# A change to a kernel

A Trainium2 kernel in raw Bass. Each change is traced through the code before it is run; then its result is given, and at the end why.

## The inputs

From the reference program:

~~~python
kernel_name = 'mk_adaln_ffn_d1_seqx_r8_1f7107'
~~~

The reference program's inputs, by name, type and shape:

~~~text
x: float32 [32, 32, 256]
itok_B_1_198: int32 [32]
L0_cond_weights: float32 [200, 32, 32]
L0_ffn_gate_w: float32 [256, 8]
L0_ffn_w1: float32 [8, 256, 1024]
L0_ffn_b1: float32 [8, 1024]
L0_ffn_w2: float32 [8, 1024, 256]
L0_ffn_b2: float32 [8, 256]
L0_ffn_wd: float32 [8, 256, 32]
L0_ffn_wu: float32 [8, 32, 256]
L0_ffn_sw1: float32 [256, 1024]
L0_ffn_sb1: float32 [1024]
L0_ffn_sw2: float32 [1024, 256]
L0_ffn_sb2: float32 [256]
L0_ffn_swd: float32 [256, 32]
L0_ffn_swu: float32 [32, 256]
~~~

## The kernel

This version passes the check below. Parts that the changes do not touch are left out, as marked.

~~~python
from contextlib import ExitStack
import concourse.bass as bass
from concourse import mybir
F32 = mybir.dt.float32
F32R = mybir.dt.float32r
BF16 = mybir.dt.bfloat16
I32 = mybir.dt.int32
U32 = mybir.dt.uint32
ALU = mybir.AluOpType
ACT = mybir.ActivationFunctionType
AX_X = mybir.AxisListType.X
P = 128
B, C, D = 32, 32, 256
T = B * C
NT = T // P
SPT = P // C
E, K = 8, 2
H = 4 * D
RANK = 32
CAP = int(T * 1.25 / E)
SLOTS = K * CAP
SHARED_SCALE = 0.2
KD = D // P
NF = H // P
HT = NF + 1
HALF = T // 2
HTILES = HALF // P
QUARTER = HALF // 2
# ... lines 29 to 32 left out
VALUES = 5
ST = (SLOTS + P - 1) // P
ST_ROWS = [min(P, SLOTS - s * P) for s in range(ST)]
LEAST = K * T // E
TILES = [ST] * (E - 1) + [LEAST // P]
SCATTERS = sum(TILES)
CHUNKS = 4
LATE_LO = 1
# ... lines 41 to 57 stand in the diff
N_BIAS = N_BIAS1 + N_SBIAS1
LOW = 3 * RANK
LOW_GATE = LOW + 2 * E
def build(nc, x, itok, cond_w, gate_w, w1, b1, w2, b2, wd, wu, sw1, sb1, sw2, sb2, swd, swu, out, slot_rows, cond_rows):
    with ExitStack() as ctx:
        def sb(name, shape, dt=F32):
            return ctx.enter_context(nc.sbuf_tensor(name, shape, dt))
# ... lines 65 to 68 left out
        hid_ps = [bank(f"hid_ps{i}") for i in range(3)]
        y_ps = [bank(f"y_ps{i}") for i in range(2)]
        turn_ps = [bank(f"turn_ps{i}") for i in range(2)]
        row_ps = bank("row_ps")
        ident = sb("ident", [P, P])
        before = sb("before", [P, P], BF16)
        ones = sb("ones", [P, P], BF16)
# ... lines 76 to 81 left out
        rank_at = sb("rank_at", [P, E])
# ... lines 83 to 86 left out
        steps_down = sb("steps_down", [P, 2, E])
        rank_tok = sb("rank_tok", [P, NT, K])
        bias_s = sb("bias_s", [P, E, NF])
# ... lines 90 to 112 left out
        values = sb("values", [P, NT, K, VALUES], BF16)
        weight_rest = sb("weight_rest", [P, NT, K])
        token_at = sb("token_at", [P, E, ST])
        at_place = sb("at_place", [P, NT, K, P], BF16)
# ... lines 117 to 122 left out
        bias_rows = sb("bias_rows", [P, P])
        bias_t = sb("bias_t", [P, N_BIAS])
        less_high = sb("less_high", [P, 1])
# ... lines 126 to 132 stand in the diff
        base = sb("base", [P, NT, D])
        xct_h = sb("xct_h", [P, KD, T], F32R)
        xct_l = sb("xct_l", [P, KD, T], F32R)
        slot_in = [sb(f"slot_in{i}", [P, ST, D]) for i in range(2)]
        xs_h = sb("xs_h", [P, KD, SLOTS], F32R)
        xs_l = sb("xs_l", [P, KD, SLOTS], F32R)
        key_values = [sb(f"key_values{k}", [P, NT, VALUES, E * ST], BF16) for k in range(K)]
        low_gate_h, low_gate_l = [x[:, :, 0:LOW_GATE] for x in (xs_h, xs_l)]
        y_t = sb("y_t", [P, KD, SLOTS])
# ... lines 142 to 144 left out
        w1_raw = sb("w1_raw", [P, KD, H])
        wd_raw = sb("wd_raw", [P, KD, RANK])
        w2_raw = sb("w2_raw", [P, NF, D])
        wu_raw = sb("wu_raw", [P, D])
        w1_h = [sb(f"w1_h{i}", [P, KD, H], F32R) for i in range(2)]
# ... lines 150 to 155 left out
        gelu_f = sb("gelu_f", [P, 3, HALF])
        scores = base[0:2 * E, :, :].rearrange("p t f -> p (t f)")[:, 0:T]
        cond_t = gelu_f[0:C, :, :].rearrange("p r n -> p (r n)")[:, 0:C * B]
        hid_h = sb("hid_h", [P, NF, HALF], F32R)
        hid_l = sb("hid_l", [P, NF, HALF], F32R)
        low_s = sb("low_s", [P, HALF], F32R)
        low_last = xct_h[:, 0, 0:QUARTER]
# ... lines 163 to 166 left out
        w1_in = sem("w1_in")
# ... lines 168 to 171 left out
        w1b_in = sem("w1b_in")
# ... lines 173 to 186 left out
        rows_by_act = sem("rows_by_act")
        rows_by_dve = sem("rows_by_dve")
        xct_made = sem("xct_made")
# ... lines 190 to 208 left out
        rank_ready = sem("rank_ready")
# ... lines 210 to 215 left out
        w1_hi = sem("w1_hi")
# ... lines 217 to 224 left out
        hid_gelu = sem("hid_gelu")
        hid_split = sem("hid_split")
        low_last_gelu = sem("low_last_gelu")
# ... lines 228 to 235 left out
        slots_hi = sem("slots_hi")
# ... lines 237 to 239 left out
        slots_sided = sem("slots_sided")
        x_v = x.rearrange("b c f -> (b c) f").rearrange("(t p) f -> p t f", p=P)
# ... lines 242 to 248 stand in the diff
        sw2_v = sw2.rearrange("(t p) f -> p t f", p=P)
        x_rows = slot_rows.rearrange("a b -> (a b)")[0:T * D].rearrange("(t f) -> t f", f=D)
        x_rows_v = x_rows.rearrange("(t g c) f -> t c g f", g=SPT, c=C)
# ... lines 252 to 254 left out
        def hid_count(u, j):
            return u * HT + (j + 1) - (1 if u == LAST else 0)
        def turned_part(g):
            return cond_b[g * C:(g + 1) * C, :, 0:TURN_D], block_v[:, g, :, 0:TURN_D]
# ... lines 259 to 272 stand in the diff
            if v > 0:
                return wd_h[par][:, :, :, :], wd_l[par][:, :, :, :]
            return [w[:, :, 0:LOW].rearrange("p k (g r) -> p k g r", g=3) for w in (low_gate_h, low_gate_l)]
        def made_count(u, j):
            if u == 1 and j == 0:
                return 2
# ... lines 279 to 288 stand in the diff
        def held_by(u, j):
            tiles = [i for i in range(1 if u == LAST else 0, j) if hid_banks(u)[i] is hid_banks(u)[j]]
            return tiles[-1] if tiles else None
        rows_bank = [y_ps[0], y_ps[1], row_ps]
# ... lines 293 to 295 left out
        def y_before(v):
            return EARLY + sum(KD if e < ROWS_FROM else TILES[e] for e in range(v - 2))
        block = ctx.enter_context(nc.Block())
        @block.sync
        def _(sp):
            at_rank = {}
            def load_first(v):
# ... lines 303 to 310 left out
                for g in range(3):
                    sp.dma_start(wu_raw[g * RANK:(g + 1) * RANK, :], wu[e] if v <= E else swu).then_inc(wu_in, 16)
                sp.dma_start(wu_raw[LOW:LOW + 2, :],
                             (b2[e] if v <= E else sb2).partition_broadcast(2)).then_inc(wu_in, 16)
                sp.wait_ge(w1_lo, v * CHUNKS)
                sp.dma_start(w1_raw[:, :, :], w1_v[e] if v <= E else sw1_v).then_inc(w1_in, 16)
            def load_second(v):
                sp.wait_ge(w2_lo, v * CHUNKS)
# ... lines 319 to 325 left out
            sp.dma_start(w1_raw[:, :, 0:H // 2], sw1_v[:, :, 0:H // 2]).then_inc(w1_in, 16)
            sp.dma_start(w1_raw[:, :, H // 2:H], sw1_v[:, :, H // 2:H]).then_inc(w1b_in, 16)
            sp.dma_start(w2_raw[:, :, :], sw2_v).then_inc(w2_in, 16)
            for g in range(3):
                sp.dma_start(wu_raw[g * RANK:(g + 1) * RANK, :], swu).then_inc(wu_in, 16)
            sp.wait_ge(rows_zero, 1)
            sp.dma_start(wu_raw[LOW:LOW + 2, :], sb2.partition_broadcast(2)).then_inc(wu_in, 16)
            for h in range(2):
                sp.wait_ge(rows_by_act, (h + 1) * len(ROWS_ON_ACT))
                sp.wait_ge(rows_by_dve, (h + 1) * len(ROWS_ON_DVE))
                for t in range(HTILES):
                    sp.dma_start(x_rows_v[h * HTILES + t], token_row[t * C:(t + 1) * C, h * SPT:(h + 1) * SPT, :]).then_inc(
# ... lines 338 to 341 left out
            sp.dma_start(spare_v, empty_row[0:64, :].unsqueeze(1).to_broadcast([64, SLOTS // 64, D])).then_inc(spare_out, 16)
# ... lines 343 to 345 left out
            sp.dma_start(out_v[:, 0:HTILES, :], base[:, 0:HTILES, :]).then_inc(base_out, 16)
# ... lines 347 to 349 left out
            sp.dma_start(out_v[:, HTILES:EARLY, :], base[:, HTILES:EARLY, :]).then_inc(base_out, 16)
# ... lines 351 to 355 left out
            sp.dma_start(base[:, EARLY:NT, :], out_v[:, EARLY:NT, :]).then_inc(sums_back, 16)
            for t in range(EARLY, NT):
                cols = slice(0, D if t < NT - 1 else P)
                sp.wait_ge(base_done, t + 1)
                sp.dma_start(out_v[:, t, cols], base[:, t, cols]).then_inc(base_out, 16)
            sp.wait_ge(base_out, 16 * (4 + QTILES))
        @block.gpsimd
        def _(pool):
            pool.memset(ident[:, :], 0.0).then_inc(ident_made, 1)
            pool.wait_ge(ident_made, 1)
            pool.affine_select(out=ident[:, :], in_=ident[:, :], compare_op=ALU.not_equal, fill=1.0, base=0,
                               pattern=[[-1, P]], channel_multiplier=1).then_inc(ident_made, 1)
# ... lines 368 to 374 stand in the diff
                      allow_small_or_imprecise_dtypes=True).then_inc(consts, 1)
            pool.wait_ge(consts, 2)
            pool.affine_select(out=before[:, :], in_=ones[:, :], compare_op=ALU.is_gt, fill=0.0, base=0,
                               pattern=[[1, P]], channel_multiplier=-1).then_inc(consts, 1)
            pool.iota(place_number[:, :], pattern=[[1, P]], base=0, channel_multiplier=0,
                      allow_small_or_imprecise_dtypes=True).then_inc(consts, 1)
            pool.iota(tile_number[:, :, :, :], pattern=[[0, NT], [0, K], [1, ST]], base=0, channel_multiplier=0,
                      allow_small_or_imprecise_dtypes=True).then_inc(consts, 1)
            pool.iota(spare_row[:, :, :], pattern=[[0, E], [P, ST]], base=T + 1, channel_multiplier=1,
                      allow_small_or_imprecise_dtypes=True).then_inc(consts, 1)
            pool.iota(values[:, :, :, 0], pattern=[[0, NT], [0, K]], base=1, channel_multiplier=1,
                      allow_small_or_imprecise_dtypes=True).then_inc(consts, 1)
            pool.iota(values[:, :, :, 1], pattern=[[1, NT], [0, K]], base=0, channel_multiplier=0,
# ... lines 388 to 394 left out
            def wd_hi_part(v, par):
# ... lines 396 to 398 left out
                pool.tensor_copy(wd_pair(v, par)[0], wd_raw[:, :, :].unsqueeze(2).to_broadcast(
                    [P, KD, 3, RANK])).then_inc(wd_hi, 1)
# ... lines 401 to 414 left out
            def combine(e, par):
# ... lines 416 to 418 left out
                for i, s in enumerate(rows_tiles(e) if e >= ROWS_FROM else range(ST)):
# ... lines 420 to 422 left out
                    pool.indirect_dma_start(
                        out=out, out_offset=bass.IndirectOffsetOnAxis(ap=slot_tok[0:n, e, s:s + 1].bitcast(U32), axis=0),
# ... lines 425 to 427 left out
            pool.wait_ge(wd_hi, 1)
            pool.wait_ge(cond_turned, 1)
# ... lines 430 to 435 stand in the diff
                                 w2_raw[:, c * FT:(c + 1) * FT, :]).then_inc(w2_hi, 1)
            wu_hi_part(0, 0)
            ranks = [0]
            def rank(ins):
                ranks[0] += 1
                ins.then_inc(ranking, 1)
                pool.wait_ge(ranking, ranks[0])
            def rank_experts():
                pool.wait_ge(used_copied, 1)
                pool.wait_ge(consts, 12)
                rank(pool.tensor_scalar(count16[:, :, :], used_raw[:, :, :], float(CAP), float(E), ALU.min, ALU.mult))
# ... lines 447 to 453 left out
                rank(pool.tensor_tensor(rank_at[:, :], is_more[:, :, 0], is_more[:, :, 1], ALU.add))
                rank(pool.tensor_tensor(has_rank[:, :, :], rank_at[:, :].unsqueeze(1).to_broadcast([P, E, E]),
                                        row_of[:, :, :], ALU.subtract))
                rank(pool.tensor_scalar(has_rank[:, :, :], has_rank[:, :, :], 0.0, None, ALU.is_equal))
                rank(pool.tensor_tensor(is_more[:, :, :], has_rank[:, :, :], col_of[:, :, :], ALU.mult))
                rank(pool.tensor_tensor(is_more[:, :, 0:4], is_more[:, :, 0:4], is_more[:, :, 4:8], ALU.add))
# ... lines 460 to 468 stand in the diff
            pool.wait_ge(sources_known, 1)
            for h in range(2):
# ... lines 471 to 489 left out
        def _(act):
# ... lines 491 to 493 left out
            def w1_chunk(v, par, c):
                if c == 0:
                    act.wait_ge(w1_in, 16 * (v + 1))
                act.activation(w1_h[par][:, :, c * FC:(c + 1) * FC], w1_raw[:, :, c * FC:(c + 1) * FC],
                               ACT.Copy).then_inc(w1_hi, 1)
            def w2_chunk(v, par, c):
                if c == 0:
                    act.wait_ge(w2_in, 16 * (v + 1))
                    if v >= 2:
                        act.wait_ge(y_made, y_before(v))
                act.activation(w2_h[par][:, c * FT:(c + 1) * FT, :], w2_raw[:, c * FT:(c + 1) * FT, :],
                               ACT.Copy).then_inc(w2_hi, 1)
# ... lines 506 to 508 left out
            act.activation(low_gate_h[:, :, LOW:LOW + E], gate_raw[:, :, :], ACT.Copy).then_inc(gate_hi, 1)
            act.wait_ge(cond_turned, 1)
            for g in ON_ACT:
                act.activation(*turned_part(g), ACT.Copy).then_inc(blocks_act, 1)
            act.wait_ge(bias_turned, 1)
            act.activation(bias_t[:, :], hid_ps[0][:, 0:N_BIAS], ACT.Copy).then_inc(bias_ready, 1)
            def copy_rows(h):
                act.wait_ge(tokens_made, h + 1)
                for g in ROWS_ON_ACT:
                    act.activation(*row_part(h, g), ACT.Copy).then_inc(rows_by_act, 1)
            def xct_hi_half(h):
                for k in range(KD):
                    act.wait_ge(xct_made, h * KD + k + 1)
                    act.activation(half_tiles(xct_h[:, k, h * HALF:(h + 1) * HALF]), in_order(xct_ps[h][k]),
                                   ACT.Copy).then_inc(xct_hi, 1)
            def copy_scores(h):
                act.wait_ge(hid_made, made_count(h, 0))
                act.activation(scores[:, h * HALF:(h + 1) * HALF], hid_bank(h, 0)[LOW:LOW_GATE, :],
                               ACT.Copy).then_inc(scores_copied, 1)
            copy_rows(0)
# ... lines 529 to 563 stand in the diff
                        "p (k e) -> p k e", k=K), ACT.Copy).then_inc(used_copied, 1)
            act.wait_ge(centred, 1)
# ... lines 566 to 573 stand in the diff
                w1_chunk(1, 1, c)
            for c in range(CHUNKS):
# ... lines 576 to 591 stand in the diff
                    act.wait_ge(y_made, y_before(e + 2) + (m + 1))
                    act.activation(y_t[:, m, :], y_ps[m][:, 0:SLOTS], ACT.Copy).then_inc(y_copied, 1)
            for e in range(E):
                period(e, e % 2)
            for j in range(1, HT):
                gelu_tile(LAST, j, QUARTER, shared_bias)
            act.wait_ge(base_done, NT + 1)
            act.dma_start(out_v[:, NT - 1, P:D], base[:, NT - 1, P:D]).then_inc(base_out, 16)
        @block.vector
        def _(dve):
            dve.memset(warm_act[:, :], 0.0).then_inc(warm_set, 1)
            dve.memset(wu_raw[LOW:P, :], 0.0).then_inc(rows_zero, 1)
            dve.memset(less_high[:, :], 0.0)
            dve.memset(low_s[LOW:P, :].bitcast(F32), 0.0).then_inc(low_ready, 1)
# ... lines 606 to 608 left out
            dve.memset(low_s[LOW:LOW + 2, :].bitcast(F32), 1.0).then_inc(low_ready, 1)
            def w1_chunk(c, par, v):
                dve.wait_ge(w1_hi, v * CHUNKS + c + 1)
                cols = slice(c * FC, (c + 1) * FC)
                dve.tensor_tensor(w1_l[par][:, :, cols], w1_raw[:, :, cols], w1_h[par][:, :, cols].bitcast(F32),
                                  ALU.subtract).then_inc(w1_lo, 1)
            def w2_chunk(c, par, v):
                dve.wait_ge(w2_hi, v * CHUNKS + c + 1)
                rows = slice(c * FT, (c + 1) * FT)
                dve.tensor_tensor(w2_l[par][:, rows, :], w2_raw[:, rows, :], w2_h[par][:, rows, :].bitcast(F32),
                                  ALU.subtract).then_inc(w2_lo, 1)
            def wd_part(par, v):
                dve.wait_ge(wd_hi, v + 1)
                hi, lo = wd_pair(v, par)
                dve.tensor_tensor(lo, wd_raw[:, :, :].unsqueeze(2).to_broadcast([P, KD, 3, RANK]), hi.bitcast(F32),
                                  ALU.subtract).then_inc(wd_lo, 1)
            def wu_part(par, v):
                dve.wait_ge(wu_hi, v + 1)
                dve.wait_ge(low_ready, 2)
                dve.scalar_tensor_tensor(out=wu_s[par][:, :], in0=wu_s[par][:, :].bitcast(F32), scalar=less_high[:, 0:1],
                                         in1=wu_raw[:, :], op0=ALU.mult, op1=ALU.add).then_inc(wu_lo, 1)
            def split_tile(u, j, n):
# ... lines 631 to 640 stand in the diff
            dve.wait_ge(cond_spread, 1)
            for g in range(SPT):
                dve.tensor_copy(*spread_part(g)).then_inc(blocks_dve, 1)
            for h in range(2):
                dve.wait_ge(tokens_made, h + 1)
                for g in ROWS_ON_DVE:
                    dve.tensor_copy(*row_part(h, g)).then_inc(rows_by_dve, 1)
            dve.wait_ge(gate_in, 16)
            dve.wait_ge(gate_hi, 1)
            dve.memset(low_gate_l[:, :, LOW:LOW_GATE].bitcast(F32), 0.0)
            dve.tensor_tensor(low_gate_h[:, :, LOW + E:LOW_GATE], gate_raw[:, :, :],
                              low_gate_h[:, :, LOW:LOW + E].bitcast(F32), ALU.subtract).then_inc(gate_lo, 1)
            wd_part(0, 0)
            def xct_lo_half(h):
                for k in range(KD):
                    dve.wait_ge(xct_hi, h * KD + k + 1)
                    cols = slice(h * HALF, (h + 1) * HALF)
                    dve.tensor_tensor(half_tiles(xct_l[:, k, cols]), in_order(xct_ps[h][k]),
# ... lines 659 to 665 stand in the diff
                steps[0] += 1
                ins.then_inc(route, 1)
# ... lines 668 to 671 left out
            step(dve.tensor_reduce(logits[:, :, :], turn_ps[0][:, 0:NT * 2 * E].rearrange(
                "p (t part e) -> p t e part", t=NT, part=2), AX_X, ALU.add))
            def choose(k):
# ... lines 675 to 677 left out
                else:
                    step(dve.scalar_tensor_tensor(out=second[:, :, :], in0=chosen[:, :, 0, :], scalar=OUT_OF_REACH,
                                                  in1=logits[:, :, :], op0=ALU.mult, op1=ALU.add))
# ... lines 681 to 716 left out
            def compare_places(k):
                dve.tensor_tensor(at_place[:, :, k, :], place_of[:, :, k:k + 1].to_broadcast([P, NT, P]),
                                  place_number[:, :].unsqueeze(1).to_broadcast([P, NT, P]),
                                  ALU.is_equal).then_inc(at_place_made, 1)
            def key_tokens():
                dve.wait_ge(rank_ready, 1)
# ... lines 723 to 725 left out
                step(dve.tensor_tensor(picked[:, :, :, :], rank_tok[:, :, :].unsqueeze(3).to_broadcast([P, NT, K, E]),
                                       col_of[:, 0, :].unsqueeze(1).unsqueeze(1).to_broadcast([P, NT, K, E]), ALU.is_equal))
                step(dve.tensor_tensor(in_tile[:, :, :, :], tile_of[:, :, :].unsqueeze(3).to_broadcast([P, NT, K, ST]),
                                       tile_number[:, :, :, :], ALU.is_equal))
                for k in range(K):
                    ins = dve.tensor_tensor(keyed[:, :, k, :, :], picked[:, :, k, :].unsqueeze(3).to_broadcast([P, NT, E, ST]),
                                            in_tile[:, :, k, :].unsqueeze(2).to_broadcast([P, NT, E, ST]), ALU.mult)
                step(ins)
            def value_tokens():
                for k in range(K):
                    dve.tensor_tensor(key_values[k][:, :, :, :],
                                      keyed[:, :, k, :, :].rearrange("p t e s -> p t (e s)").unsqueeze(2).to_broadcast(
                                          [P, NT, VALUES, E * ST]),
# ... lines 739 to 745 stand in the diff
                n = ranks.stop - ranks.start
                dve.tensor_tensor(picks[:, ranks, :, :], bias_t[:, 0:N_BIAS1].rearrange("p (e f) -> p f e", e=E).unsqueeze(
                    1).to_broadcast([P, n, NF, E]), has_rank[:, ranks, :].unsqueeze(2).to_broadcast([P, n, NF, E]),
                    ALU.mult).then_inc(bias_picked, 1)
                dve.wait_ge(bias_picked, 1 + (ranks.start > 0))
# ... lines 751 to 757 stand in the diff
                dve.scalar_tensor_tensor(out=token_at[:, :, :], in0=turned[:, 1, :, :], scalar=float(P),
                                         in1=token_at[:, :, :], op0=ALU.mult, op1=ALU.add).then_inc(side_math, 1)
                dve.tensor_tensor(slot_w[:, :, :], slot_w[:, :, :], turned[:, 3, :, :], ALU.add).then_inc(side_math, 1)
                dve.wait_ge(side_math, 4)
                dve.tensor_scalar(slot_src[:, :, :], token_at[:, :, :], -1.0, 0.0, ALU.add, ALU.max).then_inc(sources_known, 1)
                dve.tensor_scalar(slot_free[:, :, :], token_at[:, :, :], 0.0, None, ALU.is_equal).then_inc(side_math, 1)
                dve.tensor_tensor(slot_w[:, :, :], slot_w[:, :, :], turned[:, 4, :, :], ALU.add)
                dve.wait_ge(side_math, 5)
                dve.tensor_tensor(slot_row[:, :, :], slot_free[:, :, :], spare_row[:, :, :], ALU.mult).then_inc(side_math, 1)
# ... lines 767 to 769 left out
            def shared_row(t):
                dve.wait_ge(y_made, t + 1)
# ... lines 772 to 780 stand in the diff
                    dve.wait_ge(combined, e * (16 * ST))
                dve.wait_ge(slots_sided, 1)
                for s in range(ST):
                    n = ST_ROWS[s]
                    dve.wait_ge(y_turned, e * ST + (1 if s == 0 else ST))
                    src = y_ps[0][0:n, 0:D] if s == 0 else row_ps[0:n, (s - 1) * D:s * D]
                    dve.tensor_scalar(y_row[0:n, s, :], src, slot_w[0:n, e, s:s + 1], None,
                                      ALU.mult).then_inc(y_weighted, 1)
            def weigh_made(e):
                dve.wait_ge(combined, e * (16 * ST))
                dve.wait_ge(slots_sided, 1)
                for i, s in enumerate(rows_tiles(e)):
                    n = ST_ROWS[s]
                    dve.wait_ge(y_made, y_before(e + 2) + (i + 1))
                    dve.tensor_scalar(y_row[0:n, s, :], rows_bank[s][0:n, 0:D], slot_w[0:n, e, s:s + 1], None,
                                      ALU.mult).then_inc(y_weighted, 1)
            choose(0)
            split_tile(0, 0, HALF)
            choose(1)
# ... lines 800 to 817 stand in the diff
            compare_places(1)
            shared_row(1)
            key_tokens()
            make_values()
            value_tokens()
            shared_row(2)
# ... lines 824 to 833 stand in the diff
                w1_chunk(c, 1, 1)
            w2_chunk(0, 1, 1)
            shared_row(HTILES)
            slots_lo_part(0)
            w2_chunk(1, 1, 1)
            shared_row(HTILES + 1)
            def low_of_last():
                dve.wait_ge(low_last_gelu, 1)
                lo = slice(2 * RANK, LOW)
                dve.tensor_tensor(low_last[lo, :], base[lo, NT - 1, :], low_last[lo, :].bitcast(F32),
                                  ALU.subtract).then_inc(low_last_made, 1)
                dve.memset(low_last[LOW:P, :].bitcast(F32), 0.0).then_inc(low_ready, 1)
                dve.wait_ge(low_ready, 3)
# ... lines 847 to 853 stand in the diff
                        low_of_last()
                    if rows and j == 3:
# ... lines 856 to 859 left out
                    if rows and 2 <= j < LATE_LO + 2:
                        w2_chunk(CHUNKS - LATE_LO - 2 + j, 1 - par, e + 1)
                for c in range(CHUNKS):
                    w1_chunk(c, par, e + 2)
# ... lines 864 to 876 left out
            def last_row(t):
                dve.wait_ge(y_made, y_before(LAST) + (t - EARLY + 1))
                dve.wait_ge(sums_back, 16)
                for cols in [slice(0, D)] if t < NT - 1 else [slice(k * P, (k + 1) * P) for k in range(KD)]:
                    dve.scalar_tensor_tensor(out=base[:, t, cols], in0=y_ps[t % 2][:, cols], scalar=SHARED_SCALE,
                                             in1=base[:, t, cols], op0=ALU.mult, op1=ALU.add).then_inc(base_done, 1)
            weigh_made(E - 1)
            for j in range(1, HT):
                split_tile(LAST, j, QUARTER)
                if j == 2:
                    w2_chunk(CHUNKS - 1, 1, E + 1)
# ... lines 888 to 890 left out
        def _(pe):
            def three(out_ap, l_h, l_l, r_h, r_l, start, stop):
                pe.matmul(out_ap, l_h, r_h, start=start, stop=False)
                pe.matmul(out_ap, l_h, r_l, start=False, stop=False)
                return pe.matmul(out_ap, l_l, r_h, start=False, stop=stop)
            pe.wait_ge(consts, 1)
            with pe.Fori(0, WARM_UP) as _:
                for _ in range(10):
                    pe.matmul(y_ps[0][:, 0:P], ones[:, :], ones[:, :], start=True, stop=True)
            pe.wait_ge(ident_made, 2)
            pe.wait_ge(cond_in, 16)
            for d in range(TURN_D, C):
                ins = pe.transpose(y_ps[1][0:C, (d - TURN_D) * B:(d - TURN_D + 1) * B], cond_dc[:, d, :], ident[0:B, 0:B])
            ins.then_inc(cond_spread, 1)
            pe.wait_ge(biases_in, 32)
            pe.transpose(hid_ps[0][:, 0:N_BIAS], bias_rows[0:N_BIAS, :], ident[0:N_BIAS, 0:N_BIAS]).then_inc(bias_turned, 1)
            for _ in range(WARM_ON):
                pe.matmul(y_ps[0][:, 0:P], ones[:, :], ones[:, :], start=True, stop=True)
            pe.wait_ge(blocks_dve, SPT)
            pe.wait_ge(blocks_act, len(ON_ACT))
            pe.wait_ge(blocks_pool, len(ON_POOL))
            for h in range(2):
# ... lines 913 to 915 left out
                for t in range(HTILES):
                    for g in range(SPT):
                        block = slice(g * C, (g + 1) * C)
                        ins = pe.matmul(tokens_ps[h][g][t * C:(t + 1) * C, 0:D],
                                        cond_b[block, h * HTILES + t, :], x_in[block, h * HTILES + t, :],
# ... lines 921 to 933 stand in the diff
                    ins = pe.transpose(turn_ps[0][:, t * 2 * E:(t + 1) * 2 * E], scores[:, t * P:(t + 1) * P],
                                       ident[0:2 * E, 0:2 * E])
                ins.then_inc(logits_made, 1)
            def count_before():
# ... lines 938 to 940 left out
                for s in range(NT, 0, -1):
                    pe.matmul(turn_ps[0][:, s * w:(NT + 1) * w], ones[:, :], flat[:, 0:(NT + 1 - s) * w],
                              start=(s == NT), stop=False, skip_group_check=True)
                ins = pe.matmul(turn_ps[0][:, 0:NT * w], before[:, :], flat, start=False, stop=True,
                                skip_group_check=True)
                ins.then_inc(pos_made, 1)
            def shared_low(h, x_h, x_l, cols, n):
# ... lines 948 to 953 left out
                for k in range(KD):
                    pe.wait_ge(xct_lo, h * KD + k + 1)
                    ins = pe.matmul(dst, low_gate_h[:, k, :], x_l[:, k, cols], start=False, stop=(k == KD - 1))
                ins.then_inc(hid_made, 1)
            def hidden(u, j, par, v, x_h, x_l, cols, n):
                if j > 0 and (j - 1) % FT == 0:
                    pe.wait_ge(w1_lo, v * CHUNKS + ((j - 1) // FT + 1))
# ... lines 961 to 964 left out
                elif held_by(u, j) is not None:
                    pe.wait_ge(hid_gelu, hid_count(u, held_by(u, j)))
                elif u == 1:
                    pe.wait_ge(hid_gelu, hid_count(0, HT - 1))
                m = P if j > 0 else LOW
                dst = hid_bank(u, j)[0:m, 0:n]
                for k in range(KD):
                    if j == 0:
                        l_h, l_l = (w[:, k, :, :].rearrange("p g r -> p (g r)") for w in (wd_h[par], wd_l[par]))
                    else:
                        l_h, l_l = (w[:, k, (j - 1) * P:j * P] for w in (w1_h[par], w1_l[par]))
                    ins = three(dst, l_h, l_l, x_h[:, k, cols], x_l[:, k, cols], k == 0, k == KD - 1)
                ins.then_inc(hid_made, 1)
            def shared_out(h, t, midway=lambda: None):
                n = h * HTILES + t
                if t == 0:
                    pe.wait_ge(wu_lo, 1)
                    pe.wait_ge(hid_split, h * HT + 1)
# ... lines 983 to 989 stand in the diff
                for f in range(NF):
                    if n == 0 and f % FT == 0:
# ... lines 992 to 994 left out
                    if t == 0:
                        pe.wait_ge(hid_split, h * HT + (f + 2))
                    ins = three(dst, hid_h[:, f, cols], hid_l[:, f, cols], w2_h[0][:, f, :], w2_l[0][:, f, :],
                                False, f == NF - 1)
                ins.then_inc(y_made, 1)
            def expert_out(e, m, par, size):
                v = e + 1
                if m == 0:
                    pe.wait_ge(w2_lo, v * CHUNKS + CHUNKS)
# ... lines 1004 to 1010 left out
                pe.wait_ge(hid_split, hid_count(e + 2, 0))
                pe.matmul(dst, wu_s[par][:, cols], low_s[:, 0:size], start=True, stop=False)
                for f in range(NF):
                    if m == 0:
                        pe.wait_ge(hid_split, hid_count(e + 2, f + 1))
                    ins = three(dst, w2_h[par][:, f, cols], w2_l[par][:, f, cols], hid_h[:, f, 0:size],
                                hid_l[:, f, 0:size], False, f == NF - 1)
                ins.then_inc(y_made, 1)
            def rows_out(e, par, size):
                v = e + 1
                pe.wait_ge(w2_lo, v * CHUNKS + CHUNKS)
                pe.wait_ge(wu_lo, v + 1)
                pe.wait_ge(y_weighted, e * ST)
                pe.wait_ge(hid_split, hid_count(e + 2, 0))
                tiles = [s for s in rows_tiles(e) if size > s * P]
                for s in tiles:
# ... lines 1027 to 1030 left out
                    for f in range(NF):
                        if s == tiles[0]:
                            pe.wait_ge(hid_split, hid_count(e + 2, f + 1))
                        ins = three(dst, hid_h[:, f, cols], hid_l[:, f, cols], w2_h[par][:, f, :], w2_l[par][:, f, :],
                                    False, f == NF - 1)
                    ins.then_inc(y_made, 1 + (TILES[e] - len(tiles) if s == tiles[0] else 0))
            def turn_slots(e, par, tiles):
                pe.wait_ge(slots_in[par], 16 * sum(TILES[par:e + 1:2]))
# ... lines 1039 to 1043 left out
                for k in range(KD):
                    if e > 0:
                        pe.wait_ge(hid_gelu, hid_count(e + 1, max(j for j in range(HT) if hid_bank(e + 1, j) is turn_ps[k])))
                    for s in range(tiles):
                        ins = pe.transpose(turn_ps[k][:, s * P:(s + 1) * P], slot_in[par][:, s, k * P:(k + 1) * P],
                                           ident[:, :])
                    ins.then_inc(slots_turned, 1)
            def turn_results(e):
# ... lines 1052 to 1054 left out
                for m in range(KD):
                    if m > 0:
                        pe.wait_ge(y_copied, e * KD + (m + 1))
                    for s in range(ST):
                        n = ST_ROWS[s]
                        dst = (y_ps[0][0:n, m * P:(m + 1) * P] if s == 0
                               else row_ps[0:n, (s - 1) * D + m * P:(s - 1) * D + (m + 1) * P])
                        ins = pe.transpose(dst, y_t[:, m, s * P:s * P + n], ident[:, :])
                        if m == KD - 1:
                            ins.then_inc(y_turned, 1)
            def map_slots():
                pe.wait_ge(keyed_made, K)
# ... lines 1067 to 1073 stand in the diff
            half_cols = [slice(h * HALF, (h + 1) * HALF) for h in range(2)]
            first_cols = [slice(0, HALF), slice(HALF, HALF + QUARTER)]
            hidden(0, 0, 0, 0, xct_h, xct_l, half_cols[0], HALF)
            hidden(1, 0, 0, 0, xct_h, xct_l, half_cols[1], HALF)
            for h in range(2):
                cols = first_cols[h]
                for j in range(1, HT):
# ... lines 1081 to 1085 left out
                    if h == 1 and j == MAP_AT:
# ... lines 1087 to 1093 left out
            def last_quarter():
                for j in range(1, HT):
                    hidden(LAST, j, 1, E + 1, xct_h, xct_l, slice(HALF + QUARTER, T), QUARTER)
                pe.wait_ge(w2_lo, (E + 2) * CHUNKS)
# ... lines 1098 to 1100 left out
                for t in range(QTILES):
# ... lines 1102 to 1104 left out
                    for f in range(NF):
                        if t == 0:
                            pe.wait_ge(hid_split, hid_count(LAST, f + 1))
                        ins = three(dst, hid_h[:, f, cols], hid_l[:, f, cols], w2_h[1][:, f, :], w2_l[1][:, f, :],
                                    False, f == NF - 1)
                    ins.then_inc(y_made, 1)
            def experts(sizes):
                for e, size in enumerate(sizes):
                    other = (e + 1) % 2
                    pe.wait_ge(slots_lo, (e + 1) * KD)
                    for j in range(HT):
                        hidden(e + 2, j, other, e + 1, xs_h, xs_l, slice(0, size), size)
                        if 0 < e <= ROWS_FROM and j == TURNED_AT:
                            turn_results(e - 1)
                    if e < E - 1:
                        turn_slots(e + 1, other, (sizes[e + 1] + P - 1) // P)
                    if e < ROWS_FROM:
                        for m in range(KD):
                            expert_out(e, m, other, size)
                    else:
                        rows_out(e, other, size)
                last_quarter()
            pe.wait_ge(used_known, 1)
            most = pe.value_load(most_used[0:1, 0:1], min_val=0, max_val=SLOTS)
# ... lines 1129 to 1135 stand in the diff
    import numpy as np
    import concourse.bacc as bacc
    from concourse.bass_utils import run_bass_kernel_spmd
# ... lines 1139 to 1144 left out
    out = nc.dram_tensor("out_rows", (T + SLOTS, D), F32, kind="ExternalOutput").ap()
    slot_rows = nc.dram_tensor("slot_rows", (E * SLOTS, ROW), F32, kind="Internal").ap()
    cond_rows = nc.dram_tensor("cond_rows", (B, C * C), F32, kind="Internal").ap()
# ... lines 1148 to 1150 left out
~~~

## The check

Each version is built for the chip and then run in the instruction-level simulator with its race detector on. The run must end, and the outputs must be finite and agree with the reference within bounds. A version can fail by a data race, a semaphore race, a deadlock, NaN or inf, wrong values, a read of memory that it has not written, or a refusal by the build. The simulator fills memory that was never written with NaN and refuses most reads of bytes that still belong to an earlier tile. The race detector takes semaphore waits and drains, with what follows from them, as order. Queue order serves between TensorE's matmuls and transposes, except in the row-tile case below; on another engine it does not order a compute instruction's write after an earlier compute instruction's read, whatever the distance. It also counts as data races, when nothing orders them, two engines on one PSUM bank and 32-partition quadrant, reads included; two matmuls from different row tiles of one tiling mode into one bank and quadrant; and two Pool instructions in which different Q7 cores both read or both write the same 16 partitions, the cores being counted from each operand's start partition. A wait on an engine's compute instruction covers its earlier compute instructions. Most reads of SBUF or PSUM bytes last written under another tensor's name are refused, padding included.

## Change 1, to the kernel above

~~~diff
--- before.py
+++ after.py
@@ -41,17 +41,20 @@
 FC = H // CHUNKS
 FT = NF // CHUNKS
 FEW = 2 * P + P // 4
-STEP = P // 8
+STEP = P // 16
 COUNT_AT = 5
-MAP_AT = 2
+MAP_AT = 4
+RING = 5
+MOST = [min(SLOTS, K * T // (r + 1)) for r in range(E)]
 ROWS_FROM = E // 2
-STEPS_AT = (2, 4)
-SIZES = [FEW - STEP * sum(r >= s for s in STEPS_AT) for r in range(E)]
+STEPS = 5
+SIZES = [FEW - STEP * (min(r, STEPS) + (r == E - 1)) for r in range(E)]
 WARM_UP = 4
 WARM_ON = 20
 TURN_D = C // 2
 ON_ACT, ON_POOL = (3, 2), (1, 0)
 ROWS_ON_ACT, ROWS_ON_DVE = (0, 1), (2, 3)
+ROWS_TURNED = (0, 2, 1, 3)
 OUT_OF_REACH = -1.0e30
 PAST_END = float(1 << 20)
 N_BIAS1, N_SBIAS1 = E * NF, NF
@@ -126,7 +129,7 @@
         empty_row = sb("empty_row", [P, D])
         warm_act = sb("warm_act", [P, 1])
         x_in = sb("x_in", [P, NT, D])
-        cond_g = sb("cond_g", [B, C * C])
+        cond_g = sb("cond_g", [P, C * C])
         cond_b = sb("cond_b", [P, NT, C])
         picks = sb("picks", [P, E, NF, E])
         token_row = sb("token_row", [P, NT, D])
@@ -242,7 +245,7 @@
         out_v = out[0:T, :].rearrange("(t p) f -> p t f", p=P)
         spare_v = out[T:T + SLOTS, :].rearrange("(p j) f -> p j f", p=64)
         cond_v = cond_w.rearrange("s c d -> s (c d)")
-        cond_dc = cond_g[:, :].rearrange("b (c d) -> b d c", c=C)
+        cond_dc = cond_g[0:B, :].rearrange("b (c d) -> b d c", c=C)
         block_v = cond_t.rearrange("c (d t g) -> c g t d", d=C, g=SPT)
         sw1_v = sw1.rearrange("(k p) f -> p k f", p=P)
         swd_v = swd.rearrange("(k p) r -> p k r", p=P)
@@ -259,14 +262,17 @@
         def spread_part(g):
             spread = y_ps[1][0:C, :].rearrange("c (d t g) -> c g t d", t=NT, g=SPT)
             return cond_b[g * C:(g + 1) * C, :, TURN_D:C], spread[:, g, :, :]
-        tokens_ps = [[hid_ps[2], y_ps[0], row_ps, turn_ps[1]], [hid_ps[0], hid_ps[1], turn_ps[0], y_ps[1]]]
+        tokens_ps = [[hid_ps[2], y_ps[0], row_ps, turn_ps[1]], [hid_ps[0], turn_ps[0], hid_ps[1], y_ps[1]]]
         def row_part(h, g):
             return token_row[:, h * SPT + g, :], tokens_ps[h][g][:, 0:D]
-        xct_ps = [[y_ps[0], turn_ps[1]], [hid_ps[0], hid_ps[1]]]
+        xct_ps = [[hid_ps[2], row_ps], [hid_ps[0], hid_ps[1]]]
         def in_order(ap):
             return ap[:, :].rearrange("p (g t c) -> p t g c", g=SPT, t=HTILES)
         def half_tiles(ap):
             return ap.rearrange("p (t g c) -> p t g c", t=HTILES, g=SPT)
+        def gelu_at(u, j):
+            i = (hid_count(u, j) - 1) % RING
+            return gelu_f[:, i, :] if i < 3 else cond_g[:, (i - 3) * HALF:(i - 2) * HALF]
         def hid_before(v):
             return v * HT
         def wd_pair(v, par):
@@ -279,10 +285,9 @@
             return hid_count(u, j) + (1 if u == 0 and j > 0 else 0)
         def hid_banks(u):
             if u == 0:
-                six = [hid_ps[2], y_ps[1], y_ps[0], hid_ps[0], hid_ps[1], turn_ps[1]]
-                return six + six[:HT - len(six)]
+                return y_ps + [hid_ps[2], hid_ps[0], hid_ps[1], row_ps, hid_ps[2], hid_ps[0], hid_ps[1]]
             if u == 1:
-                return [row_ps] + [hid_ps[j % 3] for j in range(1, HT)]
+                return [turn_ps[1]] + [hid_ps[j % 3] for j in range(1, HT)]
             return turn_ps + hid_ps + turn_ps[:1] + hid_ps
         def hid_bank(u, j):
             return hid_banks(u)[j]
@@ -368,7 +373,7 @@
             pool.memset(ones[:, :], 1.0).then_inc(consts, 1)
             pool.wait_ge(itok_in, 16)
             pool.indirect_dma_start(
-                out=cond_g[:, :], out_offset=None, in_=cond_v,
+                out=cond_g[0:B, :], out_offset=None, in_=cond_v,
                 in_offset=bass.IndirectOffsetOnAxis(ap=itok_col[:, 0:1].bitcast(U32), axis=0)).then_inc(cond_in, 16)
             pool.memset(empty_row[:, :], 0.0).then_inc(empty_made, 1)
             pool.iota(rank_of[:, :, :], pattern=[[0, NT], [-1, E]], base=E, channel_multiplier=0,
@@ -430,6 +435,10 @@
             for g in ON_POOL:
                 pool.tensor_copy(*turned_part(g)).then_inc(blocks_pool, 1)
             pool.wait_ge(blocks_pool, len(ON_POOL))
+            for c in range(CHUNKS):
+                pool.wait_ge(w1_in if c < CHUNKS // 2 else w1b_in, 16)
+                pool.tensor_copy(w1_h[0][:, :, c * FC:(c + 1) * FC],
+                                 w1_raw[:, :, c * FC:(c + 1) * FC]).then_inc(w1_hi, 1)
             pool.wait_ge(w2_in, 16)
             for c in range(CHUNKS):
                 pool.tensor_copy(w2_h[0][:, c * FT:(c + 1) * FT, :],
@@ -460,9 +469,9 @@
                 rank(pool.tensor_tensor(is_more[:, :, 0:2], is_more[:, :, 0:2], is_more[:, :, 2:4], ALU.add))
                 rank(pool.tensor_tensor(tie[:, :], is_more[:, :, 0], is_more[:, :, 1], ALU.add))
                 pool.tensor_copy(order[:, :], tie[:, :]).then_inc(order_known, 1)
-                for i, s in enumerate(STEPS_AT):
-                    ins = pool.tensor_scalar(steps_down[:, i, :], rank_at[:, :], float(s), float(STEP), ALU.is_ge, ALU.mult)
-                ins.then_inc(rank_ready, 1)
+                pool.tensor_scalar(steps_down[:, 0, :], rank_at[:, :], float(STEPS), float(STEP), ALU.min, ALU.mult)
+                pool.tensor_scalar(steps_down[:, 1, :], rank_at[:, :], float(E - 1), float(STEP), ALU.is_equal,
+                                   ALU.mult).then_inc(rank_ready, 1)
             rank_experts()
             wd_hi_part(1, 1)
             wu_hi_part(1, 1)
@@ -529,35 +538,28 @@
             copy_rows(1)
             xct_hi_half(0)
             xct_hi_half(1)
-            for c in range(CHUNKS // 2):
-                w1_chunk(0, 0, c)
             copy_scores(0)
-            act.wait_ge(w1b_in, 16)
-            w1_chunk(0, 0, CHUNKS // 2)
-            copy_scores(1)
             def gelu_tile(u, j, n, bias):
                 act.wait_ge(hid_made, made_count(u, j))
                 if u == 1 and j == 0:
                     act.wait_ge(y_made, HTILES)
-                if u == 0 and j < 3:
-                    pass
-                else:
-                    act.wait_ge(hid_split, hid_count(u, j) - 3)
+                if hid_count(u, j) > RING:
+                    act.wait_ge(hid_split, hid_count(u, j) - RING)
                 src = hid_bank(u, j)
                 if j == 0:
-                    act.activation(gelu_f[2 * RANK:3 * RANK, 0, 0:n], src[2 * RANK:3 * RANK, 0:n], ACT.Gelu)
+                    act.activation(gelu_at(u, j)[2 * RANK:3 * RANK, 0:n], src[2 * RANK:3 * RANK, 0:n], ACT.Gelu)
                     act.activation(low_s[0:LOW, 0:n], src[0:LOW, 0:n], ACT.Gelu).then_inc(hid_gelu, 1)
                 else:
-                    act.activation(gelu_f[:, j % 3, 0:n], src[:, 0:n], ACT.Gelu, bias=bias(j - 1))
+                    act.activation(gelu_at(u, j)[:, 0:n], src[:, 0:n], ACT.Gelu, bias=bias(j - 1))
                     act.activation(hid_h[:, j - 1, 0:n], src[:, 0:n], ACT.Gelu, bias=bias(j - 1)).then_inc(hid_gelu, 1)
-            def slots_hi_part():
+            def slots_hi_part(n):
                 for k in range(KD):
-                    act.activation(xs_h[:, k, :], turn_ps[k][:, 0:SLOTS], ACT.Copy).then_inc(slots_hi, 1)
+                    act.activation(xs_h[:, k, 0:n], turn_ps[k][:, 0:n], ACT.Copy).then_inc(slots_hi, 1)
             shared_bias = lambda f: bias_t[:, N_BIAS1 + f:N_BIAS1 + f + 1]
             for j in range(HT):
                 gelu_tile(0, j, HALF, shared_bias)
                 if j == 0:
-                    w1_chunk(0, 0, CHUNKS - 1)
+                    copy_scores(1)
                 if j == COUNT_AT:
                     act.wait_ge(pos_made, 1)
                     act.activation(used_raw[:, :, :], turn_ps[0][:, NT * K * E:(NT + 1) * K * E].rearrange(
@@ -566,8 +568,8 @@
             act.activation(expd[:, :, :], expd[:, :, :], ACT.Exp).then_inc(expd_made, 1)
             act.activation(warm_act[:, :], warm_act[:, :], ACT.Gelu)
             last_cols = slice(QUARTER, 2 * QUARTER)
-            act.activation(base[2 * RANK:LOW, NT - 1, :], row_ps[2 * RANK:LOW, last_cols], ACT.Gelu)
-            act.activation(low_last[0:LOW, :], row_ps[0:LOW, last_cols], ACT.Gelu).then_inc(low_last_gelu, 1)
+            act.activation(base[2 * RANK:LOW, NT - 1, :], hid_bank(1, 0)[2 * RANK:LOW, last_cols], ACT.Gelu)
+            act.activation(low_last[0:LOW, :], hid_bank(1, 0)[0:LOW, last_cols], ACT.Gelu).then_inc(low_last_gelu, 1)
             for j in range(HT):
                 gelu_tile(1, j, QUARTER, shared_bias)
             for c in range(CHUNKS):
@@ -576,16 +578,16 @@
                 w2_chunk(1, 1, c)
                 if c == 0:
                     act.wait_ge(slots_turned, KD)
-                    slots_hi_part()
+                    slots_hi_part(MOST[0])
             def period(e, par):
                 act.wait_ge(bias_sorted, min(e, 1) + 1)
                 for j in range(HT):
-                    gelu_tile(e + 2, j, SLOTS, lambda f: bias_s[:, e, f:f + 1])
+                    gelu_tile(e + 2, j, MOST[e], lambda f: bias_s[:, e, f:f + 1])
                 for c in range(CHUNKS):
                     w1_chunk(e + 2, par, c)
                     if c == 1 and e < E - 1:
                         act.wait_ge(slots_turned, e * KD + 2 * KD)
-                        slots_hi_part()
+                        slots_hi_part(MOST[e + 1])
                 for c in range(CHUNKS):
                     w2_chunk(e + 2, par, c)
                 for m in range(KD if e < ROWS_FROM else 0):
@@ -631,10 +633,10 @@
                 dve.wait_ge(hid_gelu, hid_count(u, j))
                 if j == 0:
                     lo = slice(2 * RANK, 3 * RANK)
-                    dve.tensor_tensor(low_s[lo, 0:n], gelu_f[lo, 0, 0:n], low_s[lo, 0:n].bitcast(F32),
+                    dve.tensor_tensor(low_s[lo, 0:n], gelu_at(u, j)[lo, 0:n], low_s[lo, 0:n].bitcast(F32),
                                       ALU.subtract).then_inc(hid_split, 1)
                 else:
-                    dve.tensor_tensor(hid_l[:, j - 1, 0:n], gelu_f[:, j % 3, 0:n], hid_h[:, j - 1, 0:n].bitcast(F32),
+                    dve.tensor_tensor(hid_l[:, j - 1, 0:n], gelu_at(u, j)[:, 0:n], hid_h[:, j - 1, 0:n].bitcast(F32),
                                       ALU.subtract).then_inc(hid_split, 1)
             dve.wait_ge(cond_in, 16)
             dve.transpose(cond_t[:, 0:TURN_D * B], cond_dc[:, 0:TURN_D, :]).then_inc(cond_turned, 1)
@@ -659,7 +661,7 @@
                                       half_tiles(xct_h[:, k, cols].bitcast(F32)), ALU.subtract).then_inc(xct_lo, 1)
             xct_lo_half(0)
             xct_lo_half(1)
-            for c in range(CHUNKS - 1):
+            for c in range(CHUNKS):
                 w1_chunk(c, 0, 0)
             steps = [0]
             def step(ins):
@@ -739,7 +741,7 @@
                                       values[:, :, k, :].unsqueeze(3).to_broadcast([P, NT, VALUES, E * ST]),
                                       ALU.mult).then_inc(keyed_made, 1)
                 step(dve.tensor_tensor(used_by[:, :], used[:, 0, :], used[:, 1, :], ALU.add))
-                for i in range(len(STEPS_AT)):
+                for i in range(2):
                     step(dve.tensor_tensor(used_by[:, :], used_by[:, :], steps_down[:, i, :], ALU.add))
                 dve.tensor_reduce(most_used[:, :], used_by[:, :], AX_X, ALU.max).then_inc(used_known, 1)
             def sort_biases(ranks):
@@ -751,7 +753,7 @@
                 dve.tensor_reduce(bias_s[:, ranks, :], picks[:, ranks, :, :], AX_X, ALU.add).then_inc(bias_sorted, 1)
             def side_data():
                 dve.wait_ge(map_made, 1)
-                turned = turn_ps[1][:, 0:VALUES * E * ST].rearrange("p (v e s) -> p v e s", v=VALUES, e=E)
+                turned = row_ps[:, 0:VALUES * E * ST].rearrange("p (v e s) -> p v e s", v=VALUES, e=E)
                 dve.tensor_copy(token_at[:, :, :], turned[:, 0, :, :]).then_inc(side_math, 1)
                 dve.tensor_copy(slot_w[:, :, :], turned[:, 2, :, :]).then_inc(side_math, 1)
                 dve.wait_ge(side_math, 2)
@@ -772,9 +774,10 @@
                 dve.scalar_tensor_tensor(out=base[:, t, :], in0=y_ps[t % 2][:, 0:D], scalar=SHARED_SCALE,
                                          in1=x_in[:, t, :], op0=ALU.mult, op1=ALU.add).then_inc(base_done, 1)
             def slots_lo_part(e):
+                n = MOST[e]
                 for k in range(KD):
                     dve.wait_ge(slots_hi, e * KD + (k + 1))
-                    dve.tensor_tensor(xs_l[:, k, :], turn_ps[k][:, 0:SLOTS], xs_h[:, k, :].bitcast(F32),
+                    dve.tensor_tensor(xs_l[:, k, 0:n], turn_ps[k][:, 0:n], xs_h[:, k, 0:n].bitcast(F32),
                                       ALU.subtract).then_inc(slots_lo, 1)
             def weigh_rows(e, par):
                 if e > 0:
@@ -800,18 +803,18 @@
             dve.engine_nop().then_inc(chosen_made, 1)
             split_tile(0, 1, HALF)
             split_tile(0, 2, HALF)
-            w1_chunk(3, 0, 0)
             split_tile(0, 3, HALF)
             centre()
             split_tile(0, 4, HALF)
             split_tile(0, 5, HALF)
             wu_part(0, 0)
-            for j in range(6, HT):
-                split_tile(0, j, HALF)
-                if j < HT - 1:
-                    w2_chunk(j - 6, 0, 0)
+            w2_chunk(0, 0, 0)
+            split_tile(0, 6, HALF)
+            w2_chunk(1, 0, 0)
+            split_tile(0, 7, HALF)
             w2_chunk(2, 0, 0)
             w2_chunk(3, 0, 0)
+            split_tile(0, 8, HALF)
             place_tokens()
             shared_row(0)
             compare_places(0)
@@ -824,10 +827,10 @@
             shared_row(3)
             for j in range(HT):
                 split_tile(1, j, QUARTER)
-                if j == MAP_AT:
+                if j == MAP_AT - 1:
                     side_data()
                     sort_biases(slice(0, 1))
-                if j == MAP_AT + 2:
+                if j == MAP_AT + 1:
                     wd_part(1, 1)
                     wu_part(1, 1)
             for c in range(CHUNKS):
@@ -847,7 +850,7 @@
                 dve.memset(low_last[LOW:LOW + 2, :].bitcast(F32), 1.0).then_inc(low_last_made, 1)
             def period(e, par, rows=True):
                 for j in range(HT):
-                    split_tile(e + 2, j, SLOTS)
+                    split_tile(e + 2, j, MOST[e])
                     if e == 0 and 1 <= j < CHUNKS - 1:
                         w2_chunk(j + 1, 1, 1)
                     if e == 1 and j == HT - 1:
@@ -921,13 +924,14 @@
                                         start=True, stop=True)
                 ins.then_inc(tokens_made, 1)
             for h in range(2):
-                pe.wait_ge(rows_by_act, (h + 1) * len(ROWS_ON_ACT))
-                pe.wait_ge(rows_by_dve, (h + 1) * len(ROWS_ON_DVE))
-                for k in range(KD):
-                    for g in range(SPT):
+                for i, g in enumerate(ROWS_TURNED):
+                    pe.wait_ge(rows_by_act, h * len(ROWS_ON_ACT) + i // 2 + 1)
+                    pe.wait_ge(rows_by_dve, h * len(ROWS_ON_DVE) + i // 2 + 1)
+                    for k in range(KD):
                         ins = pe.transpose(xct_ps[h][k][:, g * P:(g + 1) * P],
                                            token_row[:, h * SPT + g, k * P:(k + 1) * P], ident[:, :])
-                    ins.then_inc(xct_made, 1)
+                        if g == ROWS_TURNED[-1]:
+                            ins.then_inc(xct_made, 1)
             def gate_tokens():
                 pe.wait_ge(scores_copied, 2)
                 for t in range(NT):
@@ -983,7 +987,7 @@
                 if n >= 2:
                     pe.wait_ge(base_done, n - 1)
                 elif n == 0:
-                    pe.wait_ge(hid_gelu, hid_count(0, HT - 1))
+                    pe.wait_ge(hid_gelu, hid_count(0, 1))
                 dst = y_ps[n % 2][:, 0:D]
                 cols = slice(t * P, (t + 1) * P)
                 pe.matmul(dst, low_s[:, cols], wu_s[0][:, :], start=True, stop=False)
@@ -1067,7 +1071,7 @@
                 for k in range(K):
                     pe.wait_ge(at_place_made, k + 1)
                     for t in range(NT):
-                        ins = pe.matmul(turn_ps[1][:, 0:VALUES * E * ST], at_place[:, t, k, :],
+                        ins = pe.matmul(row_ps[:, 0:VALUES * E * ST], at_place[:, t, k, :],
                                         key_values[k][:, t, :, :].rearrange("p v g -> p (v g)"),
                                         start=(k == 0 and t == 0), stop=(k == K - 1 and t == NT - 1))
                 ins.then_inc(map_made, 1)
@@ -1129,7 +1133,7 @@
             with pe.If(most <= FEW):
                 experts(SIZES)
             with pe.Else():
-                experts([SLOTS] * (E - 1) + [LEAST])
+                experts(MOST)
 _INS = ["x", "itok_B_1_198", "L0_cond_weights", "L0_ffn_gate_w", "L0_ffn_w1", "L0_ffn_b1", "L0_ffn_w2", "L0_ffn_b2",
         "L0_ffn_wd", "L0_ffn_wu", "L0_ffn_sw1", "L0_ffn_sb1", "L0_ffn_sw2", "L0_ffn_sb2", "L0_ffn_swd", "L0_ffn_swu"]
 def kernel(**inputs):
~~~

### Trace

Step 1. Hunks in order.
- Constants: STEP 8, MAP_AT 4, RING 5, new MOST, STEPS, SIZES, ROWS_TURNED.
- cond_g grows from B to P partitions; cond_dc and the gather take cond_g[0:B].
- tokens_ps[1], xct_ps[0], hid_banks(0) and hid_banks(1)[0] change banks; gelu_at adds two ring slots in cond_g.
- Pool now makes w1_hi for the shared weights; ACT loses those chunks. steps_down is computed by min and is_equal.
- ACT: copy_scores(1) moves, the ring wait uses RING, slots_hi_part and the gelu widths use MOST, the last low columns come from hid_bank(1, 0).
- DVE: split reads gelu_at, w1 chunk 3 moves earlier, w2 chunks are reordered, the map is read from row_ps, widths use MOST.
- PE: transposes by ROWS_TURNED, shared_out waits for hid_count(0, 1), map goes to row_ps, Else uses experts(MOST).

Step 2. Numbers. CAP = 160, SLOTS = 320, FEW = 288, ST = 3, ST_ROWS = 128, 128, 64. MOST = 320 for r = 0..5, then 292 and 256. SIZES = 288, 280, 272, 264, 256, 248, 248, 240. steps_down gives 8*min(rank,5), plus 8 at rank 7, so most <= 288 means that every count fits its size. MOST[6] = 2048//7 bounds the seventh largest count. The two sides agree.

Step 3. Does the cond_g ring overwrite live data? Its first write is gelu_at(0, 3), columns 0:512. The DVE reader ends at cond_turned, which ACT waits for. The PE reader precedes the matmuls that hid_made covers. ACT's `act.wait_ge(hid_split, hid_count(u, j) - RING)` protects reuse: at count 6, slot 0 needs split 1. Closed; the per-partition bytes of cond_g do not change.

Step 4. Can w1_hi be met by different increments? Pool makes 1..4. ACT's w1_chunk(1, 1, 0) waits `w1_in` at 32, whose DMA needs w1_lo >= 4, which needs all four Pool increments. The order holds, and DVE's chunk 3 waits for 4, which comes before anything it could block.

Step 5. Token and transpose banks. For h = 0, i = 0 PE waits for one ACT copy (g = 0, hid_ps[2]) and one DVE copy (g = 2, row_ps), exactly the two banks that xct_ps[0] overwrites. For h = 1 the waits are 3 and 3: g = 0 in hid_ps[0] and g = 2 in hid_ps[1] have been copied. By i = 2 the waits are 4 and 4, which covers g = 1 and 3. Safe.

Step 6. hid_banks(0) is y_ps[0], y_ps[1], hid_ps[2], hid_ps[0], hid_ps[1], row_ps, then hid_ps again. y_ps[0] held token group 1 and y_ps[1] held group 3 of h = 1; both had been copied before the transposes. hid_ps[2] and row_ps held xct, last read by the subtracts behind xct_lo, which shared_low waits for. `pe.wait_ge(hid_gelu, hid_count(0, 1))` is 2, after ACT's copy_scores(0) and the gelus of tiles 0 and 1 have read y_ps. These orders hold.

Step 7. turn_ps[1] as hid_banks(1)[0]: ACT reads it for low_last before gelu_tile(1, 0). Slot transposes overwrite it only after slots_in. That gather depends on sources_known, which DVE raises after split_tile(1, 3), hence after gelu (1, 0). The map in row_ps follows the gelu of tile (0, 5); its own first wait is partly left out, but key_values come late on DVE after all splits of u = 0.

Step 8. Which reads are wider than their writes? In the If branch size is 288 for e = 0, while `act.activation(y_t[:, m, :], y_ps[m][:, 0:SLOTS], ACT.Copy)` reads columns 0:320. Columns 288:320 must therefore hold something from earlier. expert_out writes only `size` columns, because its moving operands are low_s[:, 0:size] and hid_h[:, f, 0:size].

Step 9. Who wrote y_ps[0], columns 288:320, before? Before the change xct_ps[0][0] = y_ps[0] filled all 128 partitions and 512 columns (four transposes of 128 columns), and hid tile 2 of u = 0 did so again. Now the writers are: warm-up, columns 0:128; token group 1, columns 0:256; hid tile (0, 0), 512 columns; shared_out, columns 0:256. Tile (0, 0) has the stationary operand low_gate_h[:, k, :], LOW_GATE = 96 + 16 = 112 columns wide, so it reaches partitions 0:112. Partitions 112:128 of columns 288:320 have no writer.

Step 10. Could has_written or the quadrant rounding count as a write? The Trainium skill's PSUM page says that on inactive partitions of a written quadrant the bit is set but the data is untouched. So those 16 partitions by 32 columns still hold the fill of unwritten memory.

Step 11. Is y_ps[1] affected? Its tile (0, 1) writes 128 partitions by 512 columns, so no. hid_ps and row_ps got full xct writes. turn_ps[0] and turn_ps[1] get 384 columns from turn_slots at e = 0 (tiles = 3) before the 320-wide reads. Only y_ps[0] lost its full write.

Step 12. Where does the data go? y_t[112:128, 0, 288:320] is read by turn_results at s = 2 (columns 256:320), then weighted into y_row and scattered to spare rows of out. A zero weight does not remove NaN. The Else branch writes 320 columns and would hide it; which branch is taken depends on the counts. The If branch exists for the usual counts, with its limit still 288.

Step 13. The rows path: size 248 or 240 leaves part of tile 1; the dst lines are left out, but y_ps[1] and hid_h hold finite earlier values there. No further fault shows.

Step 14. Weighing. The orders examined close. The one fault is the ACT copy of y_ps[0][:, 0:320] in the first expert period, reading partitions 112:128, columns 288:320, which nothing has written since the bank changes. It does not depend on the schedule, only on the If branch. The forecast is a read of never-written memory; the same bytes would show as NaN if the read itself were let through.

Verdict before the run: it reads memory that it has not written, or goes out of bounds (chance of passing: 14 in 100).

### Result

The version read memory that it had not written, or went out of bounds.

~~~text
RuntimeError: Attempt to read data for psum tensor y_ps0 (id: 4) accessed memory that's partially uninitialized
~~~

## Trying a fix

Step 9 found it: `y_ps0` is the bank whose partitions 112:128, columns 288:320, lost their writer, and the 320-column copy reads them. A finite PE write must precede that copy. The `WARM_ON` matmuls already cover 128 partitions; moving them to columns 256:384 supplies it.

~~~diff
--- before.py
+++ after.py
@@ -909,5 +909,5 @@
             pe.transpose(hid_ps[0][:, 0:N_BIAS], bias_rows[0:N_BIAS, :], ident[0:N_BIAS, 0:N_BIAS]).then_inc(bias_turned, 1)
             for _ in range(WARM_ON):
-                pe.matmul(y_ps[0][:, 0:P], ones[:, :], ones[:, :], start=True, stop=True)
+                pe.matmul(y_ps[0][:, 2 * P:3 * P], ones[:, :], ones[:, :], start=True, stop=True)
             pe.wait_ge(blocks_dve, SPT)
             pe.wait_ge(blocks_act, len(ON_ACT))
~~~

The moved matmuls leave 128.0 in the tail, so the first expert copy reads finite data, which ends in unused slots. They stay on PE before the first token matmuls, in the same bank and with the same shape, so no order, count or space changes. The remaining risk is a second fault behind the first, in a left-out wait or in a bank move. A pass is likely. Chance of passing: 84 in 100.

The patched version passed the check.

The run confirms that writing columns 256:384 removes the refusal; the patched version was not run on a chip. It only quiets the check: the copy still reads 320 columns, and partitions 112:128 of its padding now hold 128.0. No overlap and no part of the change is given up. "A finite PE write must precede that copy" is too strong: a DVE memset of `y_ps[0]`, ordered by waits, would also serve. That the data ends in unused slots leans on left-out scatter lines.

## Why change 1 failed

The deciding rule is the check's refusal of reads of bytes that were never written, padding included. Before the change, hidden tile 8 of u = 0 protected these bytes as well as the writers that step 9 lists, since `six + six[:HT - len(six)]` with `HT` = 9 reuses the third bank.

On a chip, stale values would stay in slots 288 and up: transposes keep each slot in its own row, and under the branch's limit those slots hold no token. Printed lines therefore point to checker-only, chip not run; the scatter address lines are partly left out.

The trace in hindsight. Step 9, with the width mismatch of step 8, decided it. Step 11 is false in "Only y_ps[0] lost its full write": `turn_ps[1]` lost two as well, its place in `xct_ps[0]` and hidden tile 5 of u = 0; the 384 columns from `turn_slots` cover its 320-wide read. The other counts hold on recount: `SIZES` 288 to 240, `MOST[6]` 292, tile (0, 0) 112 partitions. The first result settles the doubt over the branch in step 12: the Else branch would write `MOST[0]` = 320 columns. Step 7 is false in "its own first wait is partly left out": `pe.wait_ge(keyed_made, K)` is printed, and DVE makes those increments after the last split of u = 0. Step 9 leaned on left-out lines for the dst of `shared_low` and its call for tile (0, 0), steps 12 and 13 for the scatter address and the rows' dst. No second fault was named, and the patched version's pass showed none.

To carry over. When PSUM banks are reassigned, look for reads wider than their latest write, and check that the remaining writers of that bank before the read together still cover every partition and column it reads, padding included.
